# A change to a kernel

A Trainium2 kernel in raw Bass. Each change is traced through the code before it is run; then its result is given, and at the end why.

## The inputs

The reference program's inputs, by name, type and shape:

~~~text
x: float32 [8, 64, 512]
ctx_1024: float32 [8, 1601, 512]
L0_xattn_Wq: float32 [512, 512]
L0_xattn_bq: float32 [512]
L0_xattn_Wk: float32 [512, 512]
L0_xattn_bk: float32 [512]
L0_xattn_Wv: float32 [512, 512]
L0_xattn_bv: float32 [512]
L0_attn_Wq: float32 [512, 512]
L0_attn_Wk: float32 [512, 512]
L0_attn_Wv: float32 [512, 512]
L0_attn_gq: float32 [32]
L0_attn_gk: float32 [32]
L0_attn_Wo: float32 [512, 512]
L0_attn_bo: float32 [512]
L0_attn_ln_w: float32 [512]
L0_attn_ln_b: float32 [512]
L0_ffn_gate_w: float32 [8, 512]
L0_ffn_w_gate: float32 [8, 256, 512]
L0_ffn_w_up: float32 [8, 256, 512]
L0_ffn_w_down: float32 [8, 512, 256]
~~~

## The kernel

This version passes the check below. Parts that the changes do not touch are left out, as marked.

~~~python
from contextlib import ExitStack
import concourse.bass as bass
from concourse import mybir
B, S, D = 8, 64, 512
KEYS = 1601
P = 128
DC = D // P
PAIRS = B // 2
FULL = KEYS // P
TAIL = KEYS - FULL * P
KT = FULL + 1
GT = 2
GROUPS = -(-KT // GT)
Q = 32
QUADS = P // Q
BLOCKS = GT * P // Q
TBLOCKS = -(-TAIL // Q)
NSPLIT = 3
SPLIT_DMAS = [[16 * n for n in (8, 16, 25)], [16 * n for n in (8, 16)], [16 * n for n in (8, 16)]]
CHUNKS = [(0, 4), (4, 8), (8, FULL), (FULL, KT)]
NCH = len(CHUNKS)
HEADS, HD = 16, 32
HPC = P // HD
THRESH, SHARP = 0.29514, 15.0
EPS = 1e-5
NORM_EPS = 1e-12
E, I = 8, 256
IC = I // P
SLOTS = P
EROWS = 512
MAXR = -(-EROWS // SLOTS)
OWN = 2
NVEC = 4
ROWV = 2 * D + 2 * HD
STEPS = ("sum", "on", "y", "stats", "norm", "a2", "v", "q", "graw", "k", "kT", "turn", "align0", "align1", "gT", "col", "o",
         "hnorm", "h", "route", "rank")
BY_SCORES = {0: ("sum",), 1: ("on",), 2: ("y",), 3: ("stats",), 4: ("norm",), 5: ("a2",), 6: ("v", "q", "graw", "k"), 7: ("kT",),
             8: ("turn",), 9: ("align0",), 10: ("align1",), 11: ("gT",), 12: ("col",)}
BY_MAX = ("o",)
BY_SUMS = {1: ("hnorm", "h"), 2: ("route",), 3: ("rank",)}
LAST_SCORES = {0: ("sum",), 1: ("on",), 2: ("y",), 3: ("stats",), 4: ("norm",), 5: ("a2",), 6: ("v",), 8: ("q", "graw")}
LAST_MAX = ("k",)
LAST_SUMS = {0: ("kT",), 2: ("turn",)}
_B, _L = PAIRS - 2, PAIRS - 1
ENDING = ((_L, "sum"), (_B, "align0"), (_B, "align1"), (_L, "on"), (_B, "gT"), (_B, "col"), (_L, "y"), (_L, "stats"),
# ... lines 46 to 48 left out
FILL = {(_L, "k"): 3, (_L, "turn"): 7, (_L, "align1"): 4, (_L, "gT"): 4, (_L, "col"): 2, (_L, "o"): 14, (_L, "h"): 4,
        (_L, "route"): 3, (_L, "rank"): 4}
TOKEN_FILL = 25
MAX_AT = {5: 0, 9: 1, 13: 2}
MOVES = NCH // 2
AFTER = dict(zip(STEPS, STEPS[1:] + ("end",)))
LINKS = {"sum": 1, "stats": 2, "q": 1, "k": 1, "o": 2, "route": 5, "rank": 2}
LINK_AT = {}
ATT_LINKS = 0
# ... lines 58 to 61 left out
SOFT_LINKS = NCH + 2
COUNT_LINKS = 3
ROUND_LINKS = 4 + E
def program(nc, A):
    f32, f16, i32 = mybir.dt.float32, mybir.dt.float16, mybir.dt.int32
    ALU, ACT, AX = mybir.AluOpType, mybir.ActivationFunctionType, mybir.AxisListType
    scale = float(D) ** -0.5
    ctx = ExitStack()
    with ctx:
        def sb(name, shape, dt=f32):
            return ctx.enter_context(nc.sbuf_tensor(name + "_sb", shape, dt))
        def sem(name):
            return ctx.enter_context(nc.semaphore(name))
        CTX = sb("CTX", [P, 2 * KT * D])
        ctxb = CTX[:, :].rearrange("p (k t d) -> p k t d", k=2, t=KT)
        CT = sb("CT", [P, 2 * 2 * DC * GT * P])
        ctxT = CT[:, :].rearrange("p (a k c n) -> p a k c n", a=2, k=2, c=DC)
        iotaS = CT[:, 0:E * SLOTS]
        PR = sb("PR", [P, KEYS + KT * P])
# ... lines 81 to 83 left out
        QK = sb("QK", [P, DC * B * S])
# ... lines 85 to 88 left out
        WV = sb("WV", [P, DC * D])
        wv = WV[:, :].rearrange("p (c n) -> p c n", c=DC)
        AW = sb("AW", [P, 3 * DC * D])
        awq, awk, awv = (AW[:, i * DC * D:(i + 1) * DC * D].rearrange("p (c n) -> p c n", c=DC) for i in range(3))
        AO = sb("AO", [P, DC * D])
        awo = AO[:, :].rearrange("p (c n) -> p c n", c=DC)
        WQK = sb("WQK", [P, 2 * DC * D])
        wq = WQK[:, 0:DC * D].rearrange("p (c n) -> p c n", c=DC)
        wkT = WQK[:, DC * D:2 * DC * D].rearrange("p (c n) -> p c n", c=DC)
        qmask = WQK[:, 0:DC * HPC * P].rearrange("p (c j n) -> p c j n", c=DC, j=HPC)
        resbd = WQK[:, DC * D:DC * D + HEADS * P].rearrange("p (h n) -> p h n", h=HEADS)
        XW = DC * 2 * I + IC * D
        FF = sb("FF", [P, OWN * XW])
        split = FF[:, 0:NSPLIT * 2 * GT * D].rearrange("p (s k b d) -> p s k b d", s=NSPLIT, k=2, d=P)
        xall = AW[:, 0:PAIRS * D].rearrange("p (a d) -> p a d", a=PAIRS)
        xn = AW[:, PAIRS * D:2 * PAIRS * D].rearrange("p (a d) -> p a d", a=PAIRS)
        xnT = AW[:, 2 * PAIRS * D:3 * PAIRS * D].rearrange("p (c n) -> p c n", c=DC)
        qpT = AO[:, :].rearrange("p (c n) -> p c n", c=DC)
# ... lines 107 to 113 left out
        def tile(name):
            return sb(name, [P, D])
# ... lines 116 to 132 left out
        before = sb("before", [P, P], f16)
# ... lines 134 to 155 left out
        slot = sb("slot", [P, PAIRS])
# ... lines 157 to 164 left out
        def bank(name, n=1):
            return ctx.enter_context(nc.psum_tensor(name, [P, n * 512], f32))
        TR = [bank("TR0"), bank("TR1")]
        SC = bank("SC", 3)
        ST = bank("ST")
        AB = [bank("A0"), bank("A1")]
        def is_last(p):
            return isinstance(p, int) and p == PAIRS - 1
        def places_of(p):
            if is_last(p):
                return x1_l, vs_l, rawT_l, normT_l, XR_l, TR[0], TR[1]
            return x1_own, vs_own, rawT_own, normT_own, XR_own, AB[0], AB[1]
        def gate_up(e):
            return AB[e % 2][:, 0:2 * IC * SLOTS].rearrange("p (m n) -> p m n", m=2 * IC)
        chunk_scores = [SC[:, lo * P:hi * P] for lo, hi in CHUNKS[:-1]] + [ST[:, 0:TAIL]]
        down_bank = [SC[:, 0:D], SC[:, D:2 * D]]
        scratch = nc.dram_tensor("rows", (B * S, 2 * D), f32, kind="Internal").ap()
        names = """passed x_in0 x_in1 wq_in wkT_in vec_in rowv_in wv_in aq_in ak_in av_in awo_in gwT_in
            half_made part_made const_made bias_made ln0_eps ln0_pow xn_made xnT_turned xnT_made
            qp_made qp_moved qk_made qk_moved c_made c_moved gmul gred masks_zeroed
            qcur_made ccur_made keysT_made turned0 turned1 moved0 moved1 scored shift_made exp_made pv_chunk rsum_made on_made on_turned pvt_made
            x_loaded xbv_made y_made x1_made x1b_made var1 pow1
            a2_made ratio_made a2_turned rawT_made normT_made v_made v_moved q_made q_sq ssq powq qh_made
            k_made k_sq ssk powk k_moved graw_made graw_moved gates_made vp_made q_turned qmask_act qmask_dve
# ... lines 189 to 191 left out
            pick_made tok_made idxg_made idxs_made x_turned xT_moved gu_made gate_made act_made y2_made yout_made
            pro_chain soft_chain att_chain round_chain""".split()
        s = {n: sem(n) for n in names}
        s_ctx = [[sem(f"ctx_in{k}{c}") for c in range(NCH)] for k in range(2)]
        s_split = [sem(f"split_in{i}") for i in range(NSPLIT)]
        s_w = [sem(f"expert_in{e}") for e in range(E)]
        s_got = [sem(f"rows_got{e}") for e in range(E)]
        s_stored = [sem(f"out_stored{i}") for i in range(2)]
        block = ctx.enter_context(nc.Block())
        def earlier(eng, name, n):
            if not isinstance(n, int) or n > 0:
                eng.wait_ge(s[name], n)
        def earlier_last(eng, name, n):
            if isinstance(n, int) and n > 0:
                eng.wait_ge(s[name], n)
        def settle(eng):
            eng.sem_inc(s["passed"], 1)
        def turned_bank(bank):
            return bank[:, :].rearrange("p (c n) -> p c n", c=DC)
        def move_numerators(eng, copy, p, c):
            lo, hi = CHUNKS[c]
            w = P if c < NCH - 1 else TAIL
            eng.wait_ge(s[f"turned{c % 2}"], MOVES * p + c // 2 + 1)
            copy(probs[0:w, lo:hi, :], TR[c % 2][0:w, 0:(hi - lo) * P].rearrange("p (t q) -> p t q", q=P)).then_inc(s[f"moved{c % 2}"], 1)
        @block.sync
        def _(sp):
            def load_ctx(b, k, c):
                lo, hi = CHUNKS[c]
                if c < NCH - 1:
                    src = A["ctx"][bass.ds(b, 1), lo * P:hi * P, :].rearrange("a (t p) d -> p (a t) d", p=P)
                    sp.dma_start(ctxb[:, k, lo:hi, :], src).then_inc(s_ctx[k][c], 16)
                else:
                    src = A["ctx"][bass.ds(b, 1), FULL * P:KEYS, :].rearrange("a p d -> p (a d)")
                    sp.dma_start(ctxb[0:TAIL, k, FULL, :], src).then_inc(s_ctx[k][c], 16)
            def load_pair(p):
                for c in range(NCH):
                    earlier(sp, "pv_chunk", NCH * (p - 1) + c + 1)
                    for k in range(2):
                        load_ctx(2 * p + k, k, c)
            def load_split(p, grp):
                before_it = [(GROUPS - 1, 1), (4, 1), (5, 1)][grp] if grp < NSPLIT else (grp - NSPLIT, 0)
                earlier(sp, "keysT_made", 2 * (GROUPS * (p - before_it[1]) + before_it[0] + 1))
                slot, n = grp % NSPLIT, BLOCKS if grp < GROUPS - 1 else TAIL // Q
                for quad in range(QUADS):
                    for k in range(2):
                        src = A["ctx"][bass.ds(2 * p + k, 1), grp * GT * P:grp * GT * P + n * Q, quad * P:(quad + 1) * P]
                        sp.dma_start(split[quad * Q:(quad + 1) * Q, slot, k, 0:n, :],
                                     src.rearrange("a (b r) d -> r (a b) d", r=Q)).then_inc(s_split[slot], 16)
                if grp == GROUPS - 1:
                    src = A["ctx"][bass.ds(2 * p, 2), KEYS - 1:KEYS, :].rearrange("k o (g d) -> (o g) k d", d=P)
                    sp.dma_start(split[0:P:Q, slot, :, n, :], src).then_inc(s_split[slot], 16)
            def load_weight(dst, name, signal):
                sp.dma_start(dst, A[name].rearrange("(c p) n -> p c n", p=P)).then_inc(s[signal], 16)
            def load_expert(e):
                sp.dma_start(wgu[e], A["wgu"][e]).then_inc(s_w[e], 16)
                sp.dma_start(wdn[e], A["wdn"][e]).then_inc(s_w[e], 16)
            def load_x(p):
                earlier(sp, "x1_made", p)
                sp.dma_start(xrow[:, :], A["x"][bass.ds(p * P, P), :]).then_inc(s["x_loaded"], 16)
            def store_rows(p):
                sp.wait_ge(s["xr_made"], p + 1)
                sp.dma_start(scratch[bass.ds(p * P, P), :], places_of(p)[4][:, :]).then_inc(s["xr_free"], 16)
            sp.sem_inc(s["xr_free"], 16)
            for i in range(2):
                src = A["x"][2 * i * P:(2 * i + 2) * P, :].rearrange("(a p) d -> p a d", p=P)
                sp.dma_start(xall[:, 2 * i:2 * i + 2, :], src).then_inc(s[f"x_in{i}"], 16)
            load_weight(wq, "wq", "wq_in")
            load_weight(wkT, "wkT", "wkT_in")
            load_x(0)
            for grp in range(5):
                load_split(0, grp)
            load_pair(0)
            load_weight(wv, "wv", "wv_in")
            sp.wait_ge(s["qp_made"], 2 * DC)
            load_weight(awq, "awq", "aq_in")
            load_weight(awk, "awk", "ak_in")
            load_weight(awv, "awv", "av_in")
            load_split(0, 5)
            load_split(0, 6)
            for grp in range(NSPLIT):
                load_split(1, grp)
            sp.wait_ge(s["qk_made"], 2 * DC)
            sp.wait_ge(s["c_made"], 1)
            load_weight(awo, "awo", "awo_in")
            load_pair(1)
            def rest_of_pair(p):
                load_split(p, 3)
                load_split(p, 4)
                load_x(p)
                load_split(p, 5)
                load_split(p, 6)
            with sp.Fori(1, PAIRS - 1) as p:
                rest_of_pair(p)
                for grp in range(NSPLIT):
                    load_split(p + 1, grp)
                load_pair(p + 1)
                store_rows(p - 1)
            rest_of_pair(PAIRS - 1)
            sp.wait_ge(s["keysT_made"], 2 * GROUPS * PAIRS)
            for e in range(OWN):
                load_expert(e)
            sp.wait_ge(s["pv_chunk"], NCH * PAIRS)
            for e in range(OWN, OWN + 4):
                load_expert(e)
            sp.wait_ge(s["y_made"], PAIRS)
            load_expert(OWN + 4)
            sp.wait_ge(s["col_made"], PAIRS)
            load_expert(E - 1)
            store_rows(PAIRS - 2)
            store_rows(PAIRS - 1)
            sp.wait_ge(s["xr_free"], 16 * PAIRS + 16)
        @block.gpsimd
        def _(pool):
            g = nc.gpsimd
            pool.dma_start(vec[:], A["vec"]).then_inc(s["vec_in"], 16)
            g.memset(nhalf[:], -0.5).then_inc(s["half_made"], 1)
            g.memset(ident[:], 0.0).then_inc(s["part_made"], 1)
            g.memset(before[:], 1.0).then_inc(s["part_made"], 1)
            pool.wait_ge(s["part_made"], 2)
# ... lines 311 to 326 left out
            for i in range(2):
                pool.wait_ge(s["ln0_eps"], i + 1)
                g.tensor_tensor(rstd[:, 2 * i:2 * i + 2], rstd[:, 2 * i:2 * i + 2], nhalf[:, 0:2], ALU.pow).then_inc(s["ln0_pow"], 1)
            def pair_queries(p):
                pool.wait_ge(s["qk_moved"], DC if isinstance(p, int) and p == 0 else 2 * DC)
                earlier(pool, "scored", GROUPS * p)
                g.tensor_copy(qcur[:], qk[:, :, bass.ds(p * P, P)]).then_inc(s["qcur_made"], 1)
            def pair_bias(p):
                pool.wait_ge(s["c_moved"], 1)
                earlier(pool, "shift_made", p)
                g.tensor_copy(ccur[:], call[:, bass.ds(p, 1)]).then_inc(s["ccur_made"], 1)
            def add_bv(p):
                pool.wait_ge(s["x_loaded"], 16 * p + 16)
                g.tensor_tensor(xrow[:], xrow[:], bv, ALU.add).then_inc(s["xbv_made"], 1)
            def attention(p, step):
                x1, vs, rawT, normT, XR, A0, A1 = places_of(p)
                if step == "norm":
                    pool.wait_ge(s["half_made"], 3)
                    pool.wait_ge(s["var1"], 3 * p + 3)
                    g.tensor_tensor(rstd[:, 0:3], rstd[:, 0:3], halves[:], ALU.pow).then_inc(s["pow1"], 1)
                elif step == "a2":
                    pool.wait_ge(s["a2_made"], p + 1)
                    g.tensor_tensor(x1[:, :], x1[:, :], bo, ALU.add).then_inc(s["x1b_made"], 1)
                elif step == "q":
                    pool.wait_ge(s["ssq"], p + 1)
                    g.tensor_tensor(rn[:, 0:HEADS], ss[:, 0:HEADS], nhalf[:, 0:HEADS], ALU.pow).then_inc(s["powq"], 1)
                elif step == "k":
                    pool.wait_ge(s["ssk"], p + 1)
                    g.tensor_tensor(rn[:, HEADS:], ss[:, HEADS:], nhalf[:, HEADS:], ALU.pow).then_inc(s["powk"], 1)
                elif step == "turn":
                    pool.wait_ge(s["gates_made"], p + 1)
                    pool.wait_ge(s["v_moved"], p + 1)
                    v3 = vs[:, :].rearrange("p (h d) -> p h d", h=HEADS)
                    g.tensor_tensor(v3, v3, gates[:, HEADS:].unsqueeze(2).to_broadcast([P, HEADS, HD]), ALU.mult).then_inc(s["vp_made"], 1)
                elif step == "hnorm":
                    pool.wait_ge(s["var3"], p + 1)
                    g.tensor_tensor(rstd[:, 3:4], rstd[:, 3:4], nhalf[:, 0:1], ALU.pow).then_inc(s["pow3"], 1)
                elif step == "rank" and not is_last(p):
                    pool.wait_ge(s["rank_made"], p + 1)
                    g.tensor_tensor(onesum[:], onesum[:], onehot[:], ALU.add).then_inc(s["sum_hot"], 1)
# ... lines 367 to 391 left out
            add_bv(PAIRS - 1)
            pool.wait_ge(s["scored"], GROUPS * PAIRS)
            g.iota(iotaS.rearrange("p (e i) -> p e i", e=E), pattern=[[EROWS, E], [1, SLOTS]], base=0, **loose).then_inc(s["iota_made"], 1)
            for p, step in ENDING:
# ... lines 396 to 399 left out
            with pool.Fori(0, nr) as r:
                pool.wait_ge(s["idxg_made"], r + 1)
                settle(pool)
                for e in range(E):
                    g.indirect_dma_start(out=got[e], out_offset=None, in_=scratch[:, :],
                                         in_offset=bass.IndirectOffsetOnAxis(ap=idxg[:, e:e + 1], axis=0)).then_inc(s_got[e], 16)
                for e in range(E):
                    if e == 0:
# ... lines 408 to 417 left out
        def _(act):
            a = nc.scalar
            def move_x0(t):
                act.wait_ge(s["xnT_turned"], t + 1)
                a.copy(xnT[:, :, t * P:(t + 1) * P], turned_bank(TR[t % 2])).then_inc(s["xnT_made"], 1)
            act.wait_ge(s["bias_made"], 1)
            a.activation(primed[:], tbias[:], ACT.Exp)
            for half in range(2):
                if half == 0:
# ... lines 427 to 429 left out
                for m in range(DC):
                    if half == 0 and m == DC - 1:
                        move_x0(2)
                        move_x0(3)
                    act.wait_ge(s["qp_made"], DC * half + m + 1)
                    a.activation(qpT[:, m, 2 * P * half:2 * P * (half + 1)], AB[m % 2][:, 0:2 * P], ACT.Identity,
                                 bias=vec[:, 0, m:m + 1]).then_inc(s["qp_moved"], 1)
            def move_qk(first, m):
                n = slice(0, P) if first else slice(P, PAIRS * P)
                act.wait_ge(s["qk_made"], (m if first else DC + m) + 1)
                a.copy(qk[:, m, n], AB[m % 2][:, n]).then_inc(s["qk_moved"], 1)
            for m in range(DC):
                move_qk(True, m)
            def exponentials(p):
                act.wait_ge(s["shift_made"], p + 1)
                earlier(act, "pv_chunk", NCH * p)
                for c, (lo, hi) in enumerate(CHUNKS):
                    keys = slice(lo * P, min(hi * P, KEYS))
                    a.activation(prow[:, keys], chunk_scores[c], ACT.Exp, bias=mx[:, NCH + 2:NCH + 3], scale=scale,
                                 accum_out=esum[:, c:c + 1]).then_inc(s["exp_made"], 1)
            def attention(p, step):
                x1, vs, rawT, normT, XR, A0, A1 = places_of(p)
                if step == "sum":
                    act.wait_ge(s["rsum_made"], p + 1)
                    act.wait_ge(s["pv_chunk"], NCH * (p + 1))
                    a.activation(on[:], ST[:, :], ACT.Identity, scale=esum[:, NCH + 1:NCH + 2]).then_inc(s["on_made"], 1)
                elif step == "on":
                    act.wait_ge(s["on_turned"], p + 1)
                    a.copy(rawT[:, :, :], turned_bank(A1)).then_inc(s["pvt_made"], 1)
                elif step == "a2":
                    act.wait_ge(s["a2_turned"], p + 1)
                    a.copy(rawT[:, :, :], turned_bank(A1)).then_inc(s["rawT_made"], 1)
                elif step == "v":
                    act.wait_ge(s["v_made"], p + 1)
                    act.wait_ge(s["ratio_made"], p + 1)
                    a.activation(vs[:, :], A0[:, :], ACT.Identity, scale=ratio[:, 0:1]).then_inc(s["v_moved"], 1)
                elif step == "q":
                    act.wait_ge(s["q_made"], p + 1)
                    a.activation(sq[:], A1[:, :], ACT.Square).then_inc(s["q_sq"], 1)
                elif step == "k":
                    act.wait_ge(s["k_made"], p + 1)
                    a.copy(kh[:], A0[:, :]).then_inc(s["k_moved"], 1)
                    act.wait_ge(s["ssq"], p + 1)
                    a.activation(sq[:], A0[:, :], ACT.Square).then_inc(s["k_sq"], 1)
                elif step == "graw":
                    act.wait_ge(s["graw_made"], p + 1)
                    a.copy(graw[:], ST[:, 0:2 * HEADS]).then_inc(s["graw_moved"], 1)
                elif step == "kT":
                    act.wait_ge(s["k_turned"], p + 1)
                    a.copy(rawT[:, :, :], turned_bank(A0)).then_inc(s["kT_made"], 1)
                elif step == "turn":
                    act.wait_ge(s["q_turned"], p + 1)
                    for j in range(2):
                        q = slice(HD * j, HD * (j + 1))
                        a.copy(qmask[q, :, j, :], turned_bank(A1)[q, :, :]).then_inc(s["qmask_act"], 1)
                    act.wait_ge(s["gates_made"], p + 1)
                    a.copy(gq[:, :].rearrange("p (h d) -> p h d", h=HEADS),
                           gates[:, 0:HEADS].unsqueeze(2).to_broadcast([P, HEADS, HD])).then_inc(s["gq_made"], 1)
                elif step in ("align0", "align1"):
                    half = int(step[-1])
                    act.wait_ge(s["scaled_made"], 2 * p + half + 1)
                    a.activation(res[:, 2 * half:2 * half + 2, :], res[:, 2 * half:2 * half + 2, :], ACT.Tanh,
                                 scale=SHARP / 2, bias=tbias[:, 0:1]).then_inc(s["res_made"], 1)
                elif step == "gT":
                    act.wait_ge(s["gq_turned"], p + 1)
                    a.copy(gqT, turned_bank(A1)).then_inc(s["gqT_made"], 1)
                elif step == "h":
                    act.wait_ge(s["h_turned"], p + 1)
                    a.copy(normT[:, :, :], turned_bank(A1)).then_inc(s["hT_made"], 1)
                elif step == "route":
                    act.wait_ge(s["top_made"], p + 1)
                    a.activation(sm[:, 2:3], sm[:, 0:1], ACT.Exp, scale=-1.0).then_inc(s["en_made"], 1)
            move_qk(False, 0)
            move_qk(False, 1)
            act.wait_ge(s["c_made"], 1)
            a.copy(call[:], AB[1][:, 0:PAIRS]).then_inc(s["c_moved"], 1)
            exponentials(0)
            move_qk(False, 2)
            move_qk(False, 3)
            for c in range(0, NCH, 2):
                move_numerators(act, a.copy, 0, c)
            def pair(p, by_scores, by_max, by_sums):
                for u in range(2 * GROUPS):
                    for step in by_scores.get(u, ()):
                        attention(p - 1, step)
                exponentials(p)
                for step in by_max:
                    attention(p - 1, step)
                move_numerators(act, a.copy, p, 0)
                for c in range(NCH):
                    for step in by_sums.get(c, ()):
                        attention(p - 1, step)
                    if c % 2 and c + 1 < NCH:
                        move_numerators(act, a.copy, p, c + 1)
# ... lines 524 to 537 left out
        def _(dve):
            v = nc.vector
            def linker(name, base):
                n = [0]
                def step(ins, settled=False):
                    n[0] += 1
                    ins.then_inc(s[name], 1)
                    dve.wait_ge(s[name], base + n[0])
                    if settled:
                        settle(dve)
                return step, n
# ... lines 549 to 560 left out
            def turn_keys(p, grp):
                if grp >= GROUPS:
                    return
                slot, n = grp % NSPLIT, BLOCKS if grp < GROUPS - 1 else TBLOCKS
                dve.wait_ge(s_split[slot], SPLIT_DMAS[slot][-1] * p + SPLIT_DMAS[slot][grp // NSPLIT])
                earlier(dve, "scored", GROUPS * p + (grp - 1 if grp else 0))
                for k in range(2):
                    v.transpose(ctxT[:, grp % 2, k, :, 0:n * Q].rearrange("p c (b r) -> p b c r", r=Q),
                                split[:, slot, k, 0:n, :].rearrange("p b (r c) -> p b c r", c=DC)).then_inc(s["keysT_made"], 1)
            def maximum(p, c):
                link, _ = linker("soft_chain", SOFT_LINKS * p + c)
                dve.wait_ge(s["scored"], GROUPS * p + min(CHUNKS[c][1] // GT, GROUPS - 1) + (c == NCH - 1))
                link(v.tensor_reduce(mx[:, c:c + 1], chunk_scores[c], AX.X, ALU.max))
            def shift(p):
                maximum(p, NCH - 1)
                link, n = linker("soft_chain", SOFT_LINKS * p + NCH)
                link(v.tensor_reduce(mx[:, NCH:NCH + 1], mx[:, 0:NCH], AX.X, ALU.max))
                dve.wait_ge(s["ccur_made"], p + 1)
                link(v.tensor_tensor(mx[:, NCH + 1:NCH + 2], mx[:, NCH:NCH + 1], ccur[:], ALU.add))
                v.tensor_scalar(mx[:, NCH + 2:NCH + 3], mx[:, NCH + 1:NCH + 2], ccur[:, 0:1], -scale,
                                ALU.subtract, ALU.mult).then_inc(s["shift_made"], 1)
                assert n[0] + NCH == SOFT_LINKS
            def heads(x):
                return x[:, :].rearrange("p (h d) -> p h d", h=HEADS)
            links_made = [ATT_LINKS * (PAIRS - 2)]
            def attention(p, step):
                x1, vs, rawT, normT, XR, A0, A1 = places_of(p)
                def start(k):
                    return linker("att_chain", links_made[0] if isinstance(p, int) else ATT_LINKS * p + LINK_AT[k])
                def statistics(link, x, i):
                    link(v.bn_stats(st[:, i, :], x), settled=True)
                    link(v.bn_aggr(mv[:, i, :], st[:, i, :]))
                link, n = start(step)
                if step == "sum":
                    dve.wait_ge(s["exp_made"], NCH * (p + 1))
                    link(v.tensor_reduce(esum[:, NCH:NCH + 1], esum[:, 0:NCH], AX.X, ALU.add))
                    v.reciprocal(esum[:, NCH + 1:NCH + 2], esum[:, NCH:NCH + 1]).then_inc(s["rsum_made"], 1)
                elif step == "y":
                    dve.wait_ge(s["y_made"], p + 1)
# ... lines 600 to 692 left out
            def choose(i):
                v.tensor_scalar(pick[:, i, :], iotaS, slot[:, i:i + 1], None, ALU.is_equal).then_inc(s["pick_made"], 1)
# ... lines 695 to 714 left out
            def pair(p, by_scores, by_max, by_sums):
                for u in range(2 * GROUPS):
                    for step in by_scores.get(u, ()):
                        attention(p - 1, step)
                    if u in MAX_AT:
                        maximum(p, MAX_AT[u])
                    if u % 2:
                        turn_keys(p, 2 + u // 2)
                shift(p)
                for step in by_max:
                    attention(p - 1, step)
                for c in range(NCH):
                    if c % 2 == 0:
                        move_numerators(dve, v.tensor_copy, p, c + 1)
                    for step in by_sums.get(c, ()):
                        attention(p - 1, step)
                    if c >= 2 and not is_last(p):
                        turn_keys(p + 1, c - 2)
# ... lines 733 to 767 left out
                def move_x(e):
                    dve.wait_ge(s["x_turned"], E * r + e + 1)
                    if e >= 2:
                        dve.wait_ge(s["gu_made"], E * r + e - 1)
                    v.tensor_copy(xsT[:, e % 2, :, :], TR[e % 2][:, 0:DC * SLOTS].rearrange("p (c n) -> p c n", c=DC)).then_inc(s["xT_moved"], 1)
                def finish(e):
                    dve.wait_ge(s["y2_made"], E * r + e + 1)
                    if e >= 2:
                        dve.wait_ge(s_stored[e % 2], 16 * ((E // 2) * r + e // 2))
                    v.tensor_tensor(yout[e % 2][0:SLOTS, :], down_bank[e % 2][0:SLOTS, :], got[e][:, D:], ALU.add).then_inc(s["yout_made"], 1)
# ... lines 778 to 794 left out
        def _(pe):
            t_ = nc.tensor
            pe.wait_ge(s["const_made"], 8)
            def turn_rows(bank, rows, n, w=P):
                for c in range(DC):
                    last = t_.transpose(bank[:, c * w:c * w + n], rows[:, c * P:(c + 1) * P], ident[0:n, 0:n])
                return last
            def project(bank, left, right):
                for c in range(DC):
                    last = t_.matmul(bank[:, :], left[:, c, :], right[:, c, :], start=(c == 0), stop=(c == DC - 1))
                return last
            def turn_x0(t):
                pe.wait_ge(s["xn_made"], t + 1)
                earlier(pe, "xnT_made", t - 1)
                turn_rows(TR[t % 2], xn[:, t, :], P).then_inc(s["xnT_turned"], 1)
            for half in range(2):
# ... lines 811 to 813 left out
                pe.wait_ge(s["wq_in"], 16)
                pe.wait_ge(s["xnT_made"], 2 * half + 2)
                for m in range(DC):
                    if half == 0 and m == DC - 1:
# ... lines 818 to 820 left out
                    for c in range(DC):
                        last = t_.matmul(AB[m % 2][:, 0:2 * P], wq[:, c, m * P:(m + 1) * P], xnT[:, c, 2 * P * half:2 * P * (half + 1)],
                                         start=(c == 0), stop=(c == DC - 1))
                    last.then_inc(s["qp_made"], 1)
            def bring(first, m):
                n = slice(0, P) if first else slice(P, PAIRS * P)
                k = m if first else DC + m
                earlier(pe, "qk_moved", k - 1)
                for c in range(DC):
                    last = t_.matmul(AB[m % 2][:, n], wkT[:, c, m:D:DC], qpT[:, c, n], start=(c == 0), stop=(c == DC - 1))
                last.then_inc(s["qk_made"], 1)
            pe.wait_ge(s["wkT_in"], 16)
            pe.wait_ge(s["qp_moved"], 2 * DC)
            for m in range(DC):
                bring(True, m)
            def score(p, grp, half):
                lo, n = grp * GT, GT * P if grp < GROUPS - 1 else TAIL
                if half == 0:
                    pe.wait_ge(s["keysT_made"], 2 * (GROUPS * p + grp + 1))
                    if grp == 0:
                        pe.wait_ge(s["qcur_made"], p + 1)
                        earlier(pe, "exp_made", NCH * p)
                    if grp == GROUPS - 1:
# ... lines 844 to 849 left out
                if half == 1:
                    last.then_inc(s["scored"], 1)
            def turn_numerators(p, c):
                lo, hi = CHUNKS[c]
                pe.wait_ge(s["exp_made"], NCH * p + c + 1)
                pe.wait_ge(s[f"moved{c % 2}"], MOVES * p + c // 2)
                for t in range(lo, hi):
                    w = P if t < FULL else TAIL
                    last = t_.transpose(TR[c % 2][0:w, (t - lo) * P:(t - lo + 1) * P], prow[:, t * P:t * P + w], ident[:, :])
                last.then_inc(s[f"turned{c % 2}"], 1)
            def weigh(p, c):
                lo, hi = CHUNKS[c]
                pe.wait_ge(s[f"moved{c % 2}"], MOVES * p + c // 2 + 1)
                if c == 0:
                    pe.wait_ge(s["exp_made"], NCH * (p + 1))
                for k in range(2):
                    pe.wait_ge(s_ctx[k][c], 16 * p + 16)
                for t in range(lo, hi):
                    w = P if t < FULL else TAIL
                    for k in range(2):
                        q = slice(k * S, (k + 1) * S)
                        last = t_.matmul(ST[q, :], probs[0:w, t, q], ctxb[0:w, k, t, :], start=(t == 0), stop=(t == KT - 1))
                last.then_inc(s["pv_chunk"], 1)
            def attention(p, step):
                x1, vs, rawT, normT, XR, A0, A1 = places_of(p)
                if step == "on":
                    pe.wait_ge(s["on_made"], p + 1)
                    turn_rows(A1, on, P).then_inc(s["on_turned"], 1)
                elif step == "y":
                    pe.wait_ge(s["pvt_made"], p + 1)
                    pe.wait_ge(s["wv_in"], 16)
                    project(A0, rawT, wv).then_inc(s["y_made"], 1)
                elif step == "a2":
                    pe.wait_ge(s["a2_made"], p + 1)
# ... lines 884 to 894 left out
                elif step == "graw":
                    pe.wait_ge(s["gred"], 2 * DC)
                    for c in range(DC):
                        last = t_.matmul(ST[:, 0:2 * HEADS], normT[:, c, :], wgate[:, c, :], start=(c == 0), stop=(c == DC - 1))
                    last.then_inc(s["graw_made"], 1)
                elif step == "kT":
                    pe.wait_ge(s["k_moved"], p + 1)
# ... lines 902 to 951 left out
            def scores(p, by_scores):
                if isinstance(p, int) and p == 0:
                    bring(False, 0)
                    bring(False, 1)
                for u in range(2 * GROUPS):
                    for step in by_scores.get(u, ()):
                        attention(p - 1, step)
                    score(p, u // 2, u % 2)
            def sums(p, by_max, by_sums):
                for step in by_max:
                    attention(p - 1, step)
                turn_numerators(p, 0)
                for c in range(NCH):
                    if c + 1 < NCH:
                        turn_numerators(p, c + 1)
                    for step in by_sums.get(c, ()):
                        attention(p - 1, step)
                    weigh(p, c)
# ... lines 970 to 985 left out
            def find_tokens(r, i):
                pe.wait_ge(s["pick_made"], PAIRS * r + i + 1)
                for e in range(E):
                    last = t_.matmul(ST[0:SLOTS, i * E + e:i * E + e + 1], pick[:, i, e * SLOTS:(e + 1) * SLOTS], token[:, i:i + 1],
                                     start=True, stop=True)
                if i == PAIRS - 1:
                    last.then_inc(s["tok_made"], 1)
            def keep_clock(n):
                for _ in range(n):
                    t_.matmul(SC[:, 2 * D:2 * D + P], ident[:], ident[:], start=True, stop=True)
# ... lines 996 to 1007 left out
                def turn_x(e):
                    pe.wait_ge(s_got[e], 16 * r + 16)
                    if e >= 2:
                        pe.wait_ge(s["xT_moved"], E * r + e - 1)
                    turn_rows(TR[e % 2], got[e], SLOTS, SLOTS).then_inc(s["x_turned"], 1)
                def down(e):
                    pe.wait_ge(s["act_made"], E * r + e + 1)
                    if e >= 2:
                        pe.wait_ge(s["yout_made"], E * r + e - 1)
                    for c in range(IC):
                        last = t_.matmul(down_bank[e % 2][0:SLOTS, :], hact[:, e % 2, c, :], wdn[e][:, c, :],
                                         start=(c == 0), stop=(c == IC - 1))
                    last.then_inc(s["y2_made"], 1)
# ... lines 1021 to 1040 left out
def kernel(**inputs):
# ... lines 1042 to 1045 left out
    def column(v):
        return v.reshape(DC, P).T
# ... lines 1048 to 1062 left out
    A = {k: nc.dram_tensor(k, v.shape, mybir.dt.from_np(v.dtype), kind="ExternalInput").ap() for k, v in arrays.items()}
    A["out"] = nc.dram_tensor("out", (B * S, D), mybir.dt.float32, kind="ExternalOutput").ap()
# ... lines 1065 to 1068 left out
~~~

## The check

Each version is built for the chip and then run in the instruction-level simulator with its race detector on. The run must end, and the outputs must be finite and agree with the reference within bounds. A version can fail by a data race, a semaphore race, a deadlock, NaN or inf, wrong values, a read of memory that it has not written, or a refusal by the build. The simulator fills memory that was never written with NaN and refuses most reads of bytes that still belong to an earlier tile. The race detector takes semaphore waits and drains, with what follows from them, as order. Queue order serves between TensorE's matmuls and transposes, except in the row-tile case below; on another engine it does not order a compute instruction's write after an earlier compute instruction's read, whatever the distance. It also counts as data races, when nothing orders them, two engines on one PSUM bank and 32-partition quadrant, reads included; two matmuls from different row tiles of one tiling mode into one bank and quadrant; and two Pool instructions in which different Q7 cores both read or both write the same 16 partitions, the cores being counted from each operand's start partition. A wait on an engine's compute instruction covers its earlier compute instructions. Most reads of SBUF or PSUM bytes last written under another tensor's name are refused, padding included.

## Change 1, to the kernel above

~~~diff
--- before.py
+++ after.py
@@ -13,10 +13,13 @@
 GROUPS = -(-KT // GT)
 Q = 32
 QUADS = P // Q
+SP_QUADS, ACT_QUADS = (0, 1), (2, 3)
 BLOCKS = GT * P // Q
 TBLOCKS = -(-TAIL // Q)
-NSPLIT = 3
-SPLIT_DMAS = [[16 * n for n in (8, 16, 25)], [16 * n for n in (8, 16)], [16 * n for n in (8, 16)]]
+FIRST_GROUPS = 3
+SPLITS = [(0, FIRST_GROUPS * BLOCKS), (FIRST_GROUPS * BLOCKS, KEYS // Q)]
+SPLIT_IN = [16 * 2 * QUADS, 16 * (2 * QUADS + 1)]
+SEGS = [(0, FIRST_GROUPS * GT)] + [(t, min(t + GT, KT)) for t in range(FIRST_GROUPS * GT, KT, GT)]
 CHUNKS = [(0, 4), (4, 8), (8, FULL), (FULL, KT)]
 NCH = len(CHUNKS)
 HEADS, HD = 16, 32
@@ -49,6 +52,7 @@
 FILL = {(_L, "k"): 3, (_L, "turn"): 7, (_L, "align1"): 4, (_L, "gT"): 4, (_L, "col"): 2, (_L, "o"): 14, (_L, "h"): 4,
         (_L, "route"): 3, (_L, "rank"): 4}
 TOKEN_FILL = 25
+SECOND_AT, NEXT_AT = 1, 7
 MAX_AT = {5: 0, 9: 1, 13: 2}
 MOVES = NCH // 2
 AFTER = dict(zip(STEPS, STEPS[1:] + ("end",)))
@@ -99,7 +103,9 @@
         resbd = WQK[:, DC * D:DC * D + HEADS * P].rearrange("p (h n) -> p h n", h=HEADS)
         XW = DC * 2 * I + IC * D
         FF = sb("FF", [P, OWN * XW])
-        split = FF[:, 0:NSPLIT * 2 * GT * D].rearrange("p (s k b d) -> p s k b d", s=NSPLIT, k=2, d=P)
+        wkP = WV[:, :].rearrange("p (c n) -> p c n", c=DC)
+        split = [FF[:, 0:2 * SPLITS[0][1] * P].rearrange("p (k b d) -> p k b d", k=2, d=P),
+                 ctxb[:, :, SEGS[1][0]:, :].rearrange("p k t d -> p k (t d)").rearrange("p k (b d) -> p k b d", d=P)]
         xall = AW[:, 0:PAIRS * D].rearrange("p (a d) -> p a d", a=PAIRS)
         xn = AW[:, PAIRS * D:2 * PAIRS * D].rearrange("p (a d) -> p a d", a=PAIRS)
         xnT = AW[:, 2 * PAIRS * D:3 * PAIRS * D].rearrange("p (c n) -> p c n", c=DC)
@@ -182,7 +188,7 @@
         names = """passed x_in0 x_in1 wq_in wkT_in vec_in rowv_in wv_in aq_in ak_in av_in awo_in gwT_in
             half_made part_made const_made bias_made ln0_eps ln0_pow xn_made xnT_turned xnT_made
             qp_made qp_moved qk_made qk_moved c_made c_moved gmul gred masks_zeroed
-            qcur_made ccur_made keysT_made turned0 turned1 moved0 moved1 scored shift_made exp_made pv_chunk rsum_made on_made on_turned pvt_made
+            wkP_made qcur_made ccur_made keysT_made turned0 turned1 moved0 moved1 scored shift_made exp_made pv_chunk rsum_made on_made on_turned pvt_made
             x_loaded xbv_made y_made x1_made x1b_made var1 pow1
             a2_made ratio_made a2_turned rawT_made normT_made v_made v_moved q_made q_sq ssq powq qh_made
             k_made k_sq ssk powk k_moved graw_made graw_moved gates_made vp_made q_turned qmask_act qmask_dve
@@ -192,8 +198,8 @@
             pick_made tok_made idxg_made idxs_made x_turned xT_moved gu_made gate_made act_made y2_made yout_made
             pro_chain soft_chain att_chain round_chain""".split()
         s = {n: sem(n) for n in names}
-        s_ctx = [[sem(f"ctx_in{k}{c}") for c in range(NCH)] for k in range(2)]
-        s_split = [sem(f"split_in{i}") for i in range(NSPLIT)]
+        s_ctx = [[sem(f"ctx_in{k}{i}") for i in range(len(SEGS))] for k in range(2)]
+        s_split = [sem(f"split_in{i}") for i in range(len(SPLITS))]
         s_w = [sem(f"expert_in{e}") for e in range(E)]
         s_got = [sem(f"rows_got{e}") for e in range(E)]
         s_stored = [sem(f"out_stored{i}") for i in range(2)]
@@ -213,33 +219,35 @@
             w = P if c < NCH - 1 else TAIL
             eng.wait_ge(s[f"turned{c % 2}"], MOVES * p + c // 2 + 1)
             copy(probs[0:w, lo:hi, :], TR[c % 2][0:w, 0:(hi - lo) * P].rearrange("p (t q) -> p t q", q=P)).then_inc(s[f"moved{c % 2}"], 1)
+        def load_split(eng, quads, p, part):
+            if part == 0:
+                earlier(eng, "keysT_made", 2 * (GROUPS * (p - 1) + FIRST_GROUPS))
+            else:
+                earlier(eng, "pv_chunk", NCH * p)
+            lo, hi = SPLITS[part]
+            for quad in quads:
+                for k in range(2):
+                    src = A["ctx"][bass.ds(2 * p + k, 1), lo * Q:hi * Q, quad * P:(quad + 1) * P]
+                    eng.dma_start(split[part][quad * Q:(quad + 1) * Q, k, 0:hi - lo, :],
+                                  src.rearrange("a (b r) d -> r (a b) d", r=Q)).then_inc(s_split[part], 16)
+            if part == 1 and 0 in quads:
+                src = A["ctx"][bass.ds(2 * p, 2), KEYS - 1:KEYS, :].rearrange("k o (g d) -> (o g) k d", d=P)
+                eng.dma_start(split[1][0:P:Q, :, hi - lo, :], src).then_inc(s_split[1], 16)
         @block.sync
         def _(sp):
-            def load_ctx(b, k, c):
-                lo, hi = CHUNKS[c]
-                if c < NCH - 1:
-                    src = A["ctx"][bass.ds(b, 1), lo * P:hi * P, :].rearrange("a (t p) d -> p (a t) d", p=P)
-                    sp.dma_start(ctxb[:, k, lo:hi, :], src).then_inc(s_ctx[k][c], 16)
+            def load_seg(p, i):
+                if i == 0:
+                    earlier(sp, "pv_chunk", NCH * (p - 1) + 2)
                 else:
-                    src = A["ctx"][bass.ds(b, 1), FULL * P:KEYS, :].rearrange("a p d -> p (a d)")
-                    sp.dma_start(ctxb[0:TAIL, k, FULL, :], src).then_inc(s_ctx[k][c], 16)
-            def load_pair(p):
-                for c in range(NCH):
-                    earlier(sp, "pv_chunk", NCH * (p - 1) + c + 1)
-                    for k in range(2):
-                        load_ctx(2 * p + k, k, c)
-            def load_split(p, grp):
-                before_it = [(GROUPS - 1, 1), (4, 1), (5, 1)][grp] if grp < NSPLIT else (grp - NSPLIT, 0)
-                earlier(sp, "keysT_made", 2 * (GROUPS * (p - before_it[1]) + before_it[0] + 1))
-                slot, n = grp % NSPLIT, BLOCKS if grp < GROUPS - 1 else TAIL // Q
-                for quad in range(QUADS):
-                    for k in range(2):
-                        src = A["ctx"][bass.ds(2 * p + k, 1), grp * GT * P:grp * GT * P + n * Q, quad * P:(quad + 1) * P]
-                        sp.dma_start(split[quad * Q:(quad + 1) * Q, slot, k, 0:n, :],
-                                     src.rearrange("a (b r) d -> r (a b) d", r=Q)).then_inc(s_split[slot], 16)
-                if grp == GROUPS - 1:
-                    src = A["ctx"][bass.ds(2 * p, 2), KEYS - 1:KEYS, :].rearrange("k o (g d) -> (o g) k d", d=P)
-                    sp.dma_start(split[0:P:Q, slot, :, n, :], src).then_inc(s_split[slot], 16)
+                    sp.wait_ge(s["keysT_made"], 2 * (GROUPS * p + FIRST_GROUPS + i))
+                lo, hi = SEGS[i]
+                for k in range(2):
+                    if hi < KT:
+                        src = A["ctx"][bass.ds(2 * p + k, 1), lo * P:hi * P, :].rearrange("a (t p) d -> p (a t) d", p=P)
+                        sp.dma_start(ctxb[:, k, lo:hi, :], src).then_inc(s_ctx[k][i], 16)
+                    else:
+                        src = A["ctx"][bass.ds(2 * p + k, 1), FULL * P:KEYS, :].rearrange("a p d -> p (a d)")
+                        sp.dma_start(ctxb[0:TAIL, k, FULL, :], src).then_inc(s_ctx[k][i], 16)
             def load_weight(dst, name, signal):
                 sp.dma_start(dst, A[name].rearrange("(c p) n -> p c n", p=P)).then_inc(s[signal], 16)
             def load_expert(e):
@@ -258,38 +266,36 @@
             load_weight(wq, "wq", "wq_in")
             load_weight(wkT, "wkT", "wkT_in")
             load_x(0)
-            for grp in range(5):
-                load_split(0, grp)
-            load_pair(0)
-            load_weight(wv, "wv", "wv_in")
+            load_split(sp, SP_QUADS, 0, 0)
+            load_split(sp, SP_QUADS, 0, 1)
+            load_seg(0, 0)
             sp.wait_ge(s["qp_made"], 2 * DC)
             load_weight(awq, "awq", "aq_in")
             load_weight(awk, "awk", "ak_in")
             load_weight(awv, "awv", "av_in")
-            load_split(0, 5)
-            load_split(0, 6)
-            for grp in range(NSPLIT):
-                load_split(1, grp)
+            load_split(sp, SP_QUADS, 1, 0)
+            for i in range(1, len(SEGS)):
+                load_seg(0, i)
             sp.wait_ge(s["qk_made"], 2 * DC)
             sp.wait_ge(s["c_made"], 1)
             load_weight(awo, "awo", "awo_in")
-            load_pair(1)
-            def rest_of_pair(p):
-                load_split(p, 3)
-                load_split(p, 4)
+            load_weight(wv, "wv", "wv_in")
+            load_seg(1, 0)
+            with sp.Fori(1, PAIRS - 1) as p:
+                load_split(sp, SP_QUADS, p, 1)
                 load_x(p)
-                load_split(p, 5)
-                load_split(p, 6)
-            with sp.Fori(1, PAIRS - 1) as p:
-                rest_of_pair(p)
-                for grp in range(NSPLIT):
-                    load_split(p + 1, grp)
-                load_pair(p + 1)
+                load_split(sp, SP_QUADS, p + 1, 0)
+                for i in range(1, len(SEGS)):
+                    load_seg(p, i)
+                load_seg(p + 1, 0)
                 store_rows(p - 1)
-            rest_of_pair(PAIRS - 1)
-            sp.wait_ge(s["keysT_made"], 2 * GROUPS * PAIRS)
+            load_split(sp, SP_QUADS, PAIRS - 1, 1)
+            load_x(PAIRS - 1)
+            sp.wait_ge(s["keysT_made"], 2 * (GROUPS * (PAIRS - 1) + FIRST_GROUPS))
             for e in range(OWN):
                 load_expert(e)
+            for i in range(1, len(SEGS)):
+                load_seg(PAIRS - 1, i)
             sp.wait_ge(s["pv_chunk"], NCH * PAIRS)
             for e in range(OWN, OWN + 4):
                 load_expert(e)
@@ -327,6 +333,10 @@
             for i in range(2):
                 pool.wait_ge(s["ln0_eps"], i + 1)
                 g.tensor_tensor(rstd[:, 2 * i:2 * i + 2], rstd[:, 2 * i:2 * i + 2], nhalf[:, 0:2], ALU.pow).then_inc(s["ln0_pow"], 1)
+            pool.wait_ge(s["wkT_in"], 16)
+            for c in range(DC):
+                g.tensor_copy(wkP[:, c, :].rearrange("p (j g r) -> p j g r", g=QUADS, r=Q),
+                              wkT[:, c, :].rearrange("p (g j r) -> p j g r", g=QUADS, r=Q)).then_inc(s["wkP_made"], 1)
             def pair_queries(p):
                 pool.wait_ge(s["qk_moved"], DC if isinstance(p, int) and p == 0 else 2 * DC)
                 earlier(pool, "scored", GROUPS * p)
@@ -420,6 +430,7 @@
             def move_x0(t):
                 act.wait_ge(s["xnT_turned"], t + 1)
                 a.copy(xnT[:, :, t * P:(t + 1) * P], turned_bank(TR[t % 2])).then_inc(s["xnT_made"], 1)
+            load_split(act, ACT_QUADS, 0, 0)
             act.wait_ge(s["bias_made"], 1)
             a.activation(primed[:], tbias[:], ACT.Exp)
             for half in range(2):
@@ -434,6 +445,8 @@
                     act.wait_ge(s["qp_made"], DC * half + m + 1)
                     a.activation(qpT[:, m, 2 * P * half:2 * P * (half + 1)], AB[m % 2][:, 0:2 * P], ACT.Identity,
                                  bias=vec[:, 0, m:m + 1]).then_inc(s["qp_moved"], 1)
+                if half == 0:
+                    load_split(act, ACT_QUADS, 0, 1)
             def move_qk(first, m):
                 n = slice(0, P) if first else slice(P, PAIRS * P)
                 act.wait_ge(s["qk_made"], (m if first else DC + m) + 1)
@@ -501,6 +514,7 @@
                     a.activation(sm[:, 2:3], sm[:, 0:1], ACT.Exp, scale=-1.0).then_inc(s["en_made"], 1)
             move_qk(False, 0)
             move_qk(False, 1)
+            load_split(act, ACT_QUADS, 1, 0)
             act.wait_ge(s["c_made"], 1)
             a.copy(call[:], AB[1][:, 0:PAIRS]).then_inc(s["c_moved"], 1)
             exponentials(0)
@@ -510,6 +524,10 @@
                 move_numerators(act, a.copy, 0, c)
             def pair(p, by_scores, by_max, by_sums):
                 for u in range(2 * GROUPS):
+                    if u == SECOND_AT:
+                        load_split(act, ACT_QUADS, p, 1)
+                    if u == NEXT_AT and not is_last(p):
+                        load_split(act, ACT_QUADS, p + 1, 0)
                     for step in by_scores.get(u, ()):
                         attention(p - 1, step)
                 exponentials(p)
@@ -561,12 +579,14 @@
             def turn_keys(p, grp):
                 if grp >= GROUPS:
                     return
-                slot, n = grp % NSPLIT, BLOCKS if grp < GROUPS - 1 else TBLOCKS
-                dve.wait_ge(s_split[slot], SPLIT_DMAS[slot][-1] * p + SPLIT_DMAS[slot][grp // NSPLIT])
+                part = int(grp >= FIRST_GROUPS)
+                n = BLOCKS if grp < GROUPS - 1 else TBLOCKS
+                at = grp * BLOCKS - SPLITS[part][0]
+                dve.wait_ge(s_split[part], SPLIT_IN[part] * (p + 1))
                 earlier(dve, "scored", GROUPS * p + (grp - 1 if grp else 0))
                 for k in range(2):
                     v.transpose(ctxT[:, grp % 2, k, :, 0:n * Q].rearrange("p c (b r) -> p b c r", r=Q),
-                                split[:, slot, k, 0:n, :].rearrange("p b (r c) -> p b c r", c=DC)).then_inc(s["keysT_made"], 1)
+                                split[part][:, k, at:at + n, :].rearrange("p b (c r) -> p b c r", c=DC)).then_inc(s["keysT_made"], 1)
             def maximum(p, c):
                 link, _ = linker("soft_chain", SOFT_LINKS * p + c)
                 dve.wait_ge(s["scored"], GROUPS * p + min(CHUNKS[c][1] // GT, GROUPS - 1) + (c == NCH - 1))
@@ -827,9 +847,9 @@
                 k = m if first else DC + m
                 earlier(pe, "qk_moved", k - 1)
                 for c in range(DC):
-                    last = t_.matmul(AB[m % 2][:, n], wkT[:, c, m:D:DC], qpT[:, c, n], start=(c == 0), stop=(c == DC - 1))
+                    last = t_.matmul(AB[m % 2][:, n], wkP[:, c, m * P:(m + 1) * P], qpT[:, c, n], start=(c == 0), stop=(c == DC - 1))
                 last.then_inc(s["qk_made"], 1)
-            pe.wait_ge(s["wkT_in"], 16)
+            pe.wait_ge(s["wkP_made"], DC)
             pe.wait_ge(s["qp_moved"], 2 * DC)
             for m in range(DC):
                 bring(True, m)
@@ -862,9 +882,11 @@
                 pe.wait_ge(s[f"moved{c % 2}"], MOVES * p + c // 2 + 1)
                 if c == 0:
                     pe.wait_ge(s["exp_made"], NCH * (p + 1))
-                for k in range(2):
-                    pe.wait_ge(s_ctx[k][c], 16 * p + 16)
                 for t in range(lo, hi):
+                    for i, (first, _) in enumerate(SEGS):
+                        if t == first:
+                            for k in range(2):
+                                pe.wait_ge(s_ctx[k][i], 16 * p + 16)
                     w = P if t < FULL else TAIL
                     for k in range(2):
                         q = slice(k * S, (k + 1) * S)
~~~

### Trace

1. Hunks in order.
- Constants: `NSPLIT`/`SPLIT_DMAS` go. `SPLITS = [(0,24),(24,50)]`, `SPLIT_IN = [128,144]`, `SEGS = [(0,6),(6,8),(8,10),(10,12),(12,13)]` arrive.
- `SECOND_AT, NEXT_AT = 1, 7` place ACT's loads.
- Views: `wkP` over WV; `split[0]` over FF; `split[1]` over CTX tiles 6..12.
- Semaphores: `wkP_made` added, `s_ctx` is 2x5, `s_split` is 2.
- `load_split` is shared by SP (quads 0,1) and ACT (quads 2,3); `load_seg` replaces `load_ctx`.
- SP order: `wv` later, segments 1..4 after the key transposes, experts 0,1 earlier.
- Pool: four copies wkT to `wkP`.
- ACT: `load_split` at five places.
- DVE `turn_keys`: new source and feature order (c r).
- PE: `bring` reads `wkP`; `weigh` waits per segment.

2. Do the views fit? `split[0]` takes 2*24*128 = 6144 columns; FF holds 2*(4*512+2*512) = 6144. `split[1]` has 7*512/128 = 28 blocks per k. Part 1 writes blocks 0..25, plus block index 26 for key 1600. Both fit.

3. Feature order. Partition quad*32+r, chunk c of `ctxT` used to hold feature quad*128+4r+c, matching `wkT[:, c, m:D:DC]`. With `(c r)` it holds quad*128+32c+r. `wkP` position j*128+g*32+r takes `wkT` position g*128+j*32+r, so column block m holds features g*128+32m+r. The two agree.

4. `wkP` bytes. Pool waits `wkT_in` and makes four increments; PE waits `wkP_made` for DC = 4. Each Pool copy keeps one start partition and a four-dimensional pattern in SBUF. Does `load_weight(wv...)` overwrite too early? It follows `sp.wait_ge(s["qk_made"], 2 * DC)`, and 8 means every `bring` has finished. The masks that later cover wkT are zeroed in lines left out; PE's products already follow the copies.

5. Counts of `s_split`. Part 0: 4 quads * 2 k * 16 = 128 per pair. Part 1 adds one DMA from SP only (`0 in quads`): 144. DVE waits `SPLIT_IN[part] * (p + 1)`, the full total, so increments from two queues cannot meet it early. Can pair 1's part 0 increments arrive before pair 0's waits? They need `keysT_made` 6, i.e. groups 0..2 transposed. Part 1 of pair 1 needs `pv_chunk` 4, behind all seven groups. Closed.

6. Reuse of CTX. Group 3 reads blocks 0..7 = columns 0..1023 = tiles 6,7, and segment 1 writes those. `load_seg(0,1)` waits 2*(0+3+1) = 8, groups 0..3 done. Segment 4 waits 14; group 6 reads blocks 24..26, all in tile 12. Middle pair p=2: `load_split(2,1)` waits `pv_chunk` 8, after every `weigh` of pair 1, each of which waited its segments, so both the reads and the DMA writes are behind it. Segment 0 of pair p+1 waits 4p+2, chunks 0 and 1 (tiles 0..7), covering tiles 0..5. `weigh` waits at t = 0, 6, 8, 10, 12. Ordered.

7. Deadlock. SP's `load_split(1,0)` needs `keysT_made` 6; group 2 needs `scored` 1, which needs `qcur_made`, then `qk_moved` 4, then PE's first four `bring`, none of which needs a later SP load. ACT waits for the same 6 only after `move_qk(False, 1)`, so PE's two `bring(False, ...)` can proceed. Segments 1..4 of pair 0 need 14, i.e. `scored` 5, which does not use `exponentials(0)`. In `pair`, ACT at u=1 waits `pv_chunk` 4p, which "sum" at u=0 already waited for. At u=7 it waits for groups 0..2 of p; DVE turns group 2 at u=1. SP's `load_x(p)` needs `x1_made` from an early step, before part 1 keys are needed. In the last pair, experts 0,1 wait 2*(21+3) = 48, the last read of `split[0]`. No cycle in the printed lines.

8. Is every byte that the last group's transpose reads written? For grp = 6, part = 1, n = TBLOCKS = 3, at = 48-24 = 24, so `split[part][:, k, at:at + n, :]` reads blocks 24, 25, 26 on all 128 partitions. The regular DMAs write `0:hi - lo` = blocks 0..25. Block 26 is written only by `split[1][0:P:Q, :, hi - lo, :]`: partitions 0, 32, 64, 96. Partitions 1..31 of each quadrant remain.

9. Who else writes them? Block 26 is 26*128 = column 3328 past tile 6, i.e. tile 12, columns 256..383. In pair 0 the segment loads before group 6 is turned are segments 0..3 at most, tiles 0..11. Segment 4 waits `keysT_made` 14, after the very transposes in question. So for pair 0 nothing printed has written those 124 partitions. Even in later pairs segment 4 fills only `ctxb[0:TAIL, k, FULL, :]`, partitions 0..64, leaving 65..95 and 97..127 unwritten.

10. Did the earlier code have the same gap? Its group 6 used slot 0 and block n = 2. Groups 0 and 3 had filled all 8 blocks of slot 0 on all partitions, so the leftover rows were old finite keys. Moving the buffer to CTX removes that cover. A zero fill of CTX in the omitted Pool lines would close it, but the diff adds none there, and the earlier kernel read the keys in tile 12 only through `ctxb[0:w, ...]` with w = 65, so those reads needed none.

11. Where do the values go? The 32x32 transpose moves rows 1..31 of block 26 to `ctxT` columns 65..95. `score` has n = TAIL = 65 for the group and `chunk_scores` takes `ST[:, 0:TAIL]`, so by the printed lines they should not reach scores or outputs. Part of `score` is left out. The fault is therefore NaN read and written by VectorE during the run, not a wrong result at the end.

12. Remaining: the tail DMA shapes agree, [4, 2, 128] on each side, and `s_ctx` has one increment of 16 per pair, k and segment. Both DMA queues used, SP and ACT, are hardware ones; the Trainium skill says only the full 16 per DMA means landed, and all waits are on full totals.

13. Weighing. Ordering, counts and layout hold. The fault found is met on every schedule: pair 0, group 6, k = 0, where VectorE transposes 124 partitions of unwritten, NaN-filled SBUF. The forecast is that NaN on the way stops the run there; the remaining chance of passing is that the run tolerates NaN in columns never used, or that an unseen line fills CTX.

Verdict before the run: it produces NaN or inf (chance of passing: 30 in 100).

### Result

The version read memory that it had not written, or went out of bounds.

~~~text
RuntimeError: Attempt to read data for sbuf tensor CTX_sb (id: 6) accessed memory that's partially uninitialized
~~~

## Trying a fix

Steps 8 and 9 found it: `CTX_sb` (id: 6) is partially uninitialized because pair 0's group 6 transposes block 26, of which 124 partitions are unwritten for each k. A repair must write them first; one early Pool fill, awaited by SP before the tail DMA, suffices.

~~~diff
--- before.py
+++ after.py
@@ -197,5 +197,5 @@
             xr_made xr_free rank_made sum_hot slot_made iota_made count_made rounds_made
             pick_made tok_made idxg_made idxs_made x_turned xT_moved gu_made gate_made act_made y2_made yout_made
-            pro_chain soft_chain att_chain round_chain""".split()
+            tail_zeroed pro_chain soft_chain att_chain round_chain""".split()
         s = {n: sem(n) for n in names}
         s_ctx = [[sem(f"ctx_in{k}{i}") for i in range(len(SEGS))] for k in range(2)]
@@ -268,4 +268,5 @@
             load_x(0)
             load_split(sp, SP_QUADS, 0, 0)
+            sp.wait_ge(s["tail_zeroed"], 1)
             load_split(sp, SP_QUADS, 0, 1)
             load_seg(0, 0)
@@ -311,4 +312,5 @@
             g = nc.gpsimd
             pool.dma_start(vec[:], A["vec"]).then_inc(s["vec_in"], 16)
+            g.memset(split[1][:, :, SPLITS[1][1] - SPLITS[1][0], :], 0.0).then_inc(s["tail_zeroed"], 1)
             g.memset(nhalf[:], -0.5).then_inc(s["half_made"], 1)
             g.memset(ident[:], 0.0).then_inc(s["part_made"], 1)
~~~

The fill covers block 26 for both k on all partitions. SP's tail DMA follows it, and VectorE's wait for 144 includes that DMA, so the transpose follows both. Later pairs leave finite bytes there. The fill waits for nothing, so SP's new wait cannot deadlock. One more semaphore must fit the limit, which likely holds. The larger risk is a second fault hidden behind the stop, in left-out lines touching `wkT` or the moved buffers. Chance of passing: 83 in 100.

The patched version passed the check.

The pass confirms that the fill cures the refused read in the simulator and that no second fault stopped the run; the patched version was not run on a chip. SP's wait also holds SP's own regular part 1 DMAs and `load_seg(0, 0)`, though only the tail DMA needs it. A wait just before that DMA in `load_split` is a narrower place. The pass also settles the doubt whether one more semaphore fits. The try's "A repair must write them first" is too strong: a version that does not read those bytes would serve too (not run).

## Why change 1 failed

The deciding rule, that VectorE may not read unwritten SBUF bytes, comes from the check. Before the change, groups 0 and 3 had filled all eight blocks of slot 0 before group 6 used it. By the printed code the rows land in unused `ctxT` columns, so a chip would likely give the same results (not run; part of `score` is left out): on that reading only the checker objects, and the fill changes no result.

The trace in hindsight. The place and cause were right, but the form of the failure was not. Steps 8 and 9 decided it. Step 11's "NaN read and written by VectorE during the run" and step 13's "NaN on the way stops the run there" are false: the simulator refused the read itself. Step 13's doubt that an unseen line fills CTX is settled; none did in time. The patched version's pass bears out, in the simulator, that no deadlock or race was hidden behind the read. Step 7's "from an early step" for `x1_made`, step 4's masks and step 11's unused columns still rest partly on left-out lines.

To carry over. When a staging buffer moves to other memory, compare the partitions and blocks that its DMAs or any other instructions have written before each first read with those that the read takes, a rounded-up tail included, since earlier full groups may have covered the padding in the old buffer.
